# A change to a kernel

A Trainium2 kernel in raw Bass. Each change is traced through the code before it is run; then its result is given, and at the end why.

## The inputs

The reference program's inputs, by name, type and shape:

~~~text
L0_attn_x: float32 [2, 2048, 128]
L0_attn_time_decay: float32 [128]
L0_attn_time_first: float32 [128]
L0_attn_time_shift: float32 [1, 1, 128]
L0_attn_Wk: float32 [128, 128]
L0_attn_Wv: float32 [128, 128]
L0_attn_Wr: float32 [128, 128]
L0_attn_Wck: float32 [512, 128]
L0_attn_Wcv: float32 [128, 512]
L0_attn_Wcr: float32 [128, 128]
L0_attn_ln1_w: float32 [128]
L0_attn_ln1_b: float32 [128]
L0_attn_ln2_w: float32 [128]
L0_attn_ln2_b: float32 [128]
L0_ffn_w1_w: float32 [512, 128]
L0_ffn_w1_s: float32 [512]
L0_ffn_w2_w: float32 [512, 128]
L0_ffn_w2_s: float32 [512]
L0_ffn_h1_w: float32 [512, 512]
L0_ffn_h1_s: float32 [512]
L0_ffn_h2_w: float32 [512, 512]
L0_ffn_h2_s: float32 [512]
L0_ffn_w3_w: float32 [128, 512]
L0_ffn_w3_s: float32 [128]
L1_attn_W_in: float32 [128, 512]
L1_attn_conv_w: float32 [4, 1, 256]
L1_attn_conv_b: float32 [256]
L1_attn_W_x: float32 [256, 96]
L1_attn_W_dt: float32 [64, 256]
L1_attn_b_dt: float32 [256]
L1_attn_A_log: float32 [256, 16]
L1_attn_D: float32 [256]
L1_attn_W_out: float32 [256, 128]
L1_ffn_gate_w: float32 [128, 8]
L1_ffn_gate_b: float32 [8]
L1_ffn_w1: float32 [8, 128, 512]
L1_ffn_w3: float32 [8, 128, 512]
L1_ffn_w2: float32 [8, 512, 128]
~~~

## The kernel

This version passes the check below. Parts that the changes do not touch are left out, as marked.

~~~python
from contextlib import ExitStack, contextmanager
import concourse.bass as bass
from concourse import mybir
F32 = mybir.dt.float32
BF16 = mybir.dt.bfloat16
F16 = mybir.dt.float16
ALU = mybir.AluOpType
ACT = mybir.ActivationFunctionType
AX = mybir.AxisListType
P = 128
B = 2
T = 2048
N = 512
NT = T // N
# ... lines 15 to 17 left out
CB = INTER // P
DST = 16
DTR = 64
TAPS = 4
E = 8
EPS = 1e-5
# ... lines 24 to 30 stand in the diff
    ("time_first", 1), ("time_shift", 1), ("ln1_w", 1), ("ln1_b", 1), ("ln2_w", 1), ("ln2_b", 1),
    ("w1_s", FC), ("w2_s", FC), ("h1_s", FC), ("h2_s", FC), ("w3_s", 1),
    ("conv_w", TAPS * CB), ("conv_b", CB), ("b_dt", CB), ("D", CB), ("A_log", CB * DST), ("gate_b", E),
):
    VECS[_name] = NV
    NV += _count
SSM_NAMES = ("logA wsum wmean wcentred carry0 centred squared variance logs rstd normed halo conv parked projected gates "
# ... lines 38 to 44 stand in the diff
    with ctx:
        def sb(name, shape, dt=F32, scope=ctx):
            return scope.enter_context(nc.sbuf_tensor(name, shape, dt))
        def sem(name):
            return ctx.enter_context(nc.semaphore(name))
        X = sb("X", [P, B, T])
# ... lines 51 to 53 left out
        sel = sb("sel", [3 * 2 * DST, 2 * DST, P], BF16)
        ssmw = sb("ssmw", [P, 2 * INTER + CB * (DTR + 6 * DST) + CB * P])
# ... lines 56 to 59 left out
        gatew = sb("gatew", [P, E])
# ... lines 61 to 64 left out
        att_loaded, ffn_loaded, ssm_loaded, gate_loaded = (
            sem(n) for n in ("att_loaded", "ffn_loaded", "ssm_loaded", "gate_loaded"))
        x_loaded = sem("x_loaded")
        smalls_ready = sem("smalls_ready")
        def ds(t, extra=0, size=N):
            return bass.ds(t * N + extra, size)
# ... lines 71 to 75 left out
        with ExitStack() as mem12:
            XA = sb("XA", [P, B, T], scope=mem12)
# ... lines 78 to 109 left out
        G.moe_hi = sb("moe_hi", [P, PIECES, 2 * FFN], F16)
        G.scored = sb("scored", [P, SCORED * N // P * E])
        G.moe_lo = sb("moe_lo", [P, PIECES, 2 * FFN], F16)
# ... lines 113 to 119 left out
def finish(nc, ctx, src, outT):
    done = ctx.enter_context(nc.semaphore("out_done"))
# ... lines 122 to 134 left out
def phase_time_mix(nc, G):
    vec, X, XA, G2, col, ds = G.vec, G.X, G.XA, G.G2, G.col, G.ds
    mem = ExitStack()
    with mem:
        def sb(name, shape, dt=F32):
            return mem.enter_context(nc.sbuf_tensor(name, shape, dt))
# ... lines 141 to 160 left out
        R = [mem.enter_context(nc.psum_tensor(f"pR1_{b}", [P, N], F32)) for b in range(B)]
# ... lines 162 to 164 left out
        S = mem.enter_context(semaphores_of_phase(nc, "tm_", names))
        block = mem.enter_context(nc.Block())
        def at(t, b):
            return t * B + (b + 1)
        @block.sync
        def _(sp):
            sp.dma_start(X[:, 0, 0:N], G.xT[:, 0, 0:N]).then_inc(S["x_row0"], 16)
            sp.dma_start(X[:, 1, 0:N], G.xT[:, 1, 0:N]).then_inc(S["x_row1"], 16)
            sp.wait_ge(S["x_row1"], 16)
            sp.dma_start(X[:, :, N:2 * N], G.xT[:, :, N:2 * N]).then_inc(G.x_loaded, 16)
            with sp.Fori(2, NT) as t:
                sp.wait_ge(G.x_loaded, t * 16 - 16)
                sp.dma_start(X[:, :, ds(t)], G.xT[:, :, ds(t)]).then_inc(G.x_loaded, 16)
# ... lines 178 to 185 left out
        def _(pe):
            def keep_busy(count):
                for _ in range(count):
                    nc.tensor.matmul(K[0][:], sq[:, 0, 0:P], sq[:, 0, :], start=True, stop=True)
            def centre(t):
                if t >= 1:
                    pe.wait_ge(G.x_loaded, t * 16)
                for b in range(B):
# ... lines 194 to 199 left out
                    nc.tensor.matmul(C[b][:], G.centre, X[:, b, ds(t)], start=True, stop=True).then_inc(S["centred"], 1)
# ... lines 201 to 233 left out
            def ln2_centre(t):
                for b in range(B):
# ... lines 236 to 239 left out
                    nc.tensor.matmul(C[b][:], G.centre, XA[:, b, ds(t)], start=True, stop=True).then_inc(S["centred2"], 1)
# ... lines 241 to 541 left out
def phase_ffn(nc, G):
    vec, X, XA, G2, col, ds = G.vec, G.X, G.XA, G.G2, G.col, G.ds
# ... lines 544 to 546 left out
    with mem:
        def sb(name, shape, dt=F32):
            return mem.enter_context(nc.sbuf_tensor(name, shape, dt))
        scaled = sb("scaled2", [P, B, N])
# ... lines 551 to 581 left out
        R = [mem.enter_context(nc.psum_tensor(f"pR2_{i}", [P, N], F32)) for i in range(4)]
# ... lines 583 to 593 left out
        S = mem.enter_context(semaphores_of_phase(nc, "ffn_", names))
        block = mem.enter_context(nc.Block())
        def at(t, b):
            return t * B + (b + 1)
        def nth(t, b, f):
            return t * (B * FC) + (b * FC + f + 1)
        GROUPS = 2 * B * FC
# ... lines 601 to 613 left out
        def _(pe):
# ... lines 615 to 703 left out
            def body(t, first, last_):
# ... lines 705 to 723 left out
                for g in range(GROUPS):
                    layer, b, o = group(g)
                    hi, lo, ready, up = ((A_hi, A_lo, S["hidden_low"], S["up1"]), (B_hi, B_lo, S["gelu1_low"], S["up2"]))[layer]
# ... lines 727 to 779 left out
        def _(act):
# ... lines 781 to 862 left out
            def body(t, first, last_):
# ... lines 864 to 879 left out
                for g in range(GROUPS):
                    layer, b, o = group(g)
                    scales, up, done, low_before, low = (
# ... lines 883 to 947 left out
        def _(dve):
# ... lines 949 to 960 left out
            def mixing(t, rows_):
# ... lines 962 to 966 left out
                for b in rows_:
                    dve.wait_ge(S["tsg"], at(t, b))
                    nc.vector.scalar_tensor_tensor(out=mix[:, b, :], in0=G2[:, b, ds(t, 1)], scalar=G.one_m_ts,
                                                   in1=tsg[:, b, :], op0=ALU.mult, op1=ALU.add).then_inc(S["mixed"], 1)
# ... lines 971 to 988 left out
            def gated(t, b):
                dve.wait_ge(S["values"], at(t, b))
                dve.wait_ge(S["gate"], at(t, b))
                nc.vector.scalar_tensor_tensor(out=rc[:, b, :], in0=rc[:, b, :], scalar=1.0, in1=Y[b][:],
                                               op0=ALU.add, op1=ALU.mult).then_inc(S["gated"], 1)
            def residual(t, b):
                dve.wait_ge(S["gated"], at(t, b))
                nc.vector.scalar_tensor_tensor(out=z[:, b, :], in0=rc[:, b, :], scalar=0.5 / (WS * KS),
                                               in1=XA[:, b, ds(t)], op0=ALU.mult, op1=ALU.add).then_inc(S["residual"], 1)
# ... lines 998 to 1127 left out
            nc.vector.tensor_tensor(G.xn3[:, TAPS - 1:], R[0][:], mix[:, 0, :], ALU.mult).then_inc(G.ssm["normed"], 1)
# ... lines 1129 to 1144 left out
def is_last(t, b):
    return isinstance(t, int) and t == NT - 1 and b == B - 1
# ... lines 1147 to 1150 left out
def wait_past(engine, semaphore, count):
    if not isinstance(count, int) or count > 0:
        engine.wait_ge(semaphore, count)
def phase_ssm(nc, G):
    vec, X, col, ds = G.vec, G.X, G.col, G.ds
    mem = ExitStack()
    BC = 2 * DST
    LAG = 3
    RING = 4
    with mem:
        def sb(name, shape, dt=F32):
            return mem.enter_context(nc.sbuf_tensor(name, shape, dt))
# ... lines 1163 to 1169 left out
        sgate = [G.sgate3, sb("sgate3_1", [P, CB, N])]
        scaled = sb("scaled3", [P, B, N])
        ygate = sb("ygate3", [P, CB, N])
        tsb = sb("tsb3", [DTR, B, N])
        split = sb("split3", [3 * BC, B, N], BF16)
# ... lines 1175 to 1178 left out
        hs = sb("hs3", [P, RING, CB, N])
        skip = sb("skip3", [P, CB, P])
        csb = sb("csb3", [P, RING, 1, N])
        prod = sb("prod3", [P, RING, CB, N])
        carry = sb("carry3", [P, B, DST, CB])
        raw = sb("raw3", [P, 2, 2 * FFN])
        YB = [mem.enter_context(nc.psum_tensor(f"pY3_{c}", [P, N], F32)) for c in range(CB)]
        DD = mem.enter_context(nc.psum_tensor("pD3", [P, 2 * CB, N], F32))
        c_rows = nc.dram_tensor("ssm_c", (NT * B, DST, N), F32, kind="Internal").ap()
        Q = [mem.enter_context(nc.psum_tensor(f"pQ3_{i}", [P, N], F32)) for i in range(2)]
        S = G.ssm
        block = mem.enter_context(nc.Block())
        def at(t, b):
            return t * B + (b + 1)
        def chunk(t, b, c, of=CB):
            return t * (B * of) + (b * of + c + 1)
        def state(t, b, n):
            return t * (B * DST) + (b * DST + n + 1)
        def slot(b, n):
            return (b * DST + n) % RING
        def slot_before(t, b, n):
            return state(t, b, n) - RING
# ... lines 1201 to 1204 left out
        def landed(t, b, n):
            return 16 * (t * (B * DST // RING) + (b * DST + n) // RING + 1)
# ... lines 1207 to 1215 left out
        def _(sp):
            sp.dma_start(G.gatew[:, :], G.gate_w).then_inc(G.gate_loaded, 16)
# ... lines 1218 to 1223 left out
            def rows_out(t, b):
                sp.wait_ge(S["whole"], at(t, b))
                sp.dma_start(c_rows[t * B + b, :, :], rest[3 * BC - DST:3 * BC, b, :]).then_inc(S["c_out"], 16)
            def spread_C(t, b, n):
                if n == 0:
                    sp.wait_ge(S["c_out"], 16 * at(t, b))
                wait_past(sp, S["prod"], slot_before(t, b, n))
                sp.dma_start(csb[:, slot(b, n), 0, :], c_rows[t * B + b, n:n + 1, :].to_broadcast([P, N]))\
                  .then_inc(S[f"c_in{n % RING}"], 16)
# ... lines 1233 to 1246 left out
        def _(pe):
            def prep(t, b, step):
                if step == 0:
                    wait_past(pe, S["relu"], chunk(t, b, 0) - 1)
                    wait_past(pe, S["scaledC"], at(t, b) - 3)
                    nc.tensor.matmul(Q[0][:], G.centre, X[:, b, ds(t)], start=True, stop=True)\
                      .then_inc(S["centred"], 1)
                elif step == 1:
                    pe.wait_ge(S["squared"], at(t, b))
                    wait_past(pe, S["logC"], at(t, b) - 3)
                    nc.tensor.matmul(Q[1][:], G.ones, sq[:, b, :], start=True, stop=True).then_inc(S["variance"], 1)
                elif step in (2, 3, 4, 5):
                    c, half_ = divmod(step - 2, 2)
                    if step == 2:
                        pe.wait_ge(S["normed"], at(t, b))
# ... lines 1262 to 1279 left out
                elif step == 9:
                    pe.wait_ge(S["ts_in"], at(t, b))
                    pe.wait_ge(S["whole"], at(t, b))
                    for c in range(CB):
                        nc.tensor.matmul(Q[c][:], G.dtw[:, c * P:(c + 1) * P], tsb[:, b, :],
                                         start=True, stop=True).then_inc(S["dt_in"], 1)
            def next_stage(n):
                i, step = divmod(n, 2)
                if step == 0:
                    pe.wait_ge(S["addedC"], i + 1)
                    if i == 0:
                        pe.wait_ge(S["relu"], NT * B * CB)
                        pe.wait_ge(S["scaledC"], NT * B - 2)
# ... lines 1293 to 1300 stand in the diff
                    pe.wait_ge(S["next_squared"], i + 1)
                    if i >= 1:
# ... lines 1303 to 1321 stand in the diff
                    for c in range(CB):
                        last = nc.tensor.matmul(Q[0][:], G.wout[:, c, :], ygate[:, c, :],
                                                start=c == 0, stop=c == CB - 1)
                    last.then_inc(S["down"], 1)
                elif step == 1:
                    pe.wait_ge(S["squaredC"], at(t, b))
                    nc.tensor.matmul(Q[1][:], G.ones, sq[:, b, :], start=True, stop=True)\
                      .then_inc(S["varianceC"], 1)
            def keep_busy(count):
                for _ in range(count):
# ... lines 1332 to 1339 stand in the diff
                    last = nc.tensor.matmul(YB[c][:], G.ident, prod[:, slot(b, n), c, :],
                                            start=n == 0, stop=n == DST - 1)
                last.then_inc(S["acc"], 1)
            def skip_product(b):
                for c in range(CB):
                    nc.tensor.matmul(YB[c][:], skip[:, c, :], h[b][:, c, :], start=False, stop=False)
            def body(t, b):
                for n in range(DST):
                    if n == 0:
                        pe.wait_ge(S["split3"], at(t, b))
                    wait_past(pe, S["scan"], state(t, b, n) - 2)
                    nc.tensor.matmul(bcastB(n), G.sel[:, n, :], split[:, b, :], start=True, stop=True)\
                      .then_inc(S["bcastB"], 1)
                    if n < LAG and not is_first(t, b):
                        accumulate(*before(t, b), DST - LAG + n)
                    if not is_last(t, b) and n in PE_PREP:
# ... lines 1356 to 1363 stand in the diff
                        accumulate(t, b, n - LAG)
# ... lines 1365 to 1373 stand in the diff
            for c in range(CB):
                nc.tensor.matmul(YB[c][:], G.dtw[:, c * P:(c + 1) * P], tsb[:, 0, :], start=True, stop=True)\
                  .then_inc(S["dt_in"], 1)
            keep_busy(20).then_inc(S["warm"], 1)
            pe.wait_ge(S["skips"], CB)
            pe.wait_ge(S["relu"], CB)
# ... lines 1380 to 1389 stand in the diff
                act.wait_ge(variance, at(t, b))
                nc.scalar.activation(lnv[:, b, :], Q[1][:], ACT.Ln, bias=G.eps_c).then_inc(log, 1)
                act.wait_ge(log, at(t, b))
                nc.scalar.activation(rstd[:, b, :], lnv[:, b, :], ACT.Exp, scale=-0.5).then_inc(done, 1)
            def prep(t, b, step):
                if step == 0:
                    act.wait_ge(S["centred"], at(t, b))
                    nc.scalar.activation(sq[:, b, :], Q[0][:], ACT.Square).then_inc(S["squared"], 1)
                elif step == 1:
                    inverse_root(S["variance"], S["logs"], S["rstd"], t, b)
                elif step in (2, 3):
                    c = step - 2
                    act.wait_ge(S["conv"], chunk(t, b, c))
                    wait_past(act, S["ygated"], at(t, b) - B)
                    nc.scalar.activation(h[b][:, c, :], Q[c][:], ACT.Identity, bias=col("conv_b", c))\
                      .then_inc(S["parked"], 1)
                elif step == 4:
                    act.wait_ge(S["parked"], chunk(t, b, CB - 1))
                    nc.scalar.activation(h[b][:, :, :], h[b][:, :, :], ACT.Silu).then_inc(S["h"], 1)
                    for c in range(CB):
                        act.wait_ge(S["projected"], chunk(t, b, c))
                        nc.scalar.activation(sgate[b][:, c, :], Q[c][:], ACT.Silu).then_inc(S["gates"], 1)
                    act.preload_act_table_set("natural_log_exp_and_others")
                elif step == 5:
                    act.wait_ge(S["xproj"], chunk(t, b, 0))
                    wait_past(act, S["bcastB"], state(t, b, 0) - 1 - DST)
                    nc.scalar.activation(split[:, b, :], Q[1][0:3 * BC, :], ACT.Copy).then_inc(S["split1"], 1)
                    nc.scalar.activation(rest[:, b, :], Q[1][0:3 * BC, :], ACT.Copy).then_inc(S["whole"], 1)
                elif step == 6:
                    act.wait_ge(S["xproj"], chunk(t, b, 1))
                    nc.scalar.activation(tsb[:, b, :], Q[0][0:DTR, :], ACT.Copy).then_inc(S["ts_in"], 1)
                elif step == 7:
                    for c in range(CB):
                        act.wait_ge(S["dt_in"], chunk(t, b, c))
                        wait_past(act, S["dBu"], state(t, b, 0) - 1 - DST)
# ... lines 1425 to 1428 left out
                elif step == 8:
                    act.wait_ge(S["magnitude"], chunk(t, b, CB - 1))
                    nc.scalar.activation(dtu[:, b, :, :], dtu[:, b, :, :], ACT.Exp, scale=-1.0).then_inc(S["expm"], 1)
                    if not is_first(t, b):
                        act.wait_ge(S["rest1"], at(t, b))
                        nc.scalar.activation(split[0:2 * BC, b, :], rest[0:2 * BC, b, :], ACT.Copy).then_inc(S["split2"], 1)
# ... lines 1435 to 1437 left out
            def next_stage(n):
                i, step = divmod(n, 2)
                if step == 0:
                    act.wait_ge(S["next_centred"], i + 1)
                    if i == 0:
                        act.wait_ge(S["split3"], NT * B)
                        act.wait_ge(S["c_out"], 16 * NT * B)
                        act.wait_ge(S["scaledC"], NT * B - 2)
                    if i >= 2:
                        act.wait_ge(S["next_normed"], i - 1)
                        act.wait_ge(S["ygated"], NT * B - 1)
                    nc.scalar.activation(sq[:, i % 2, :], Q[0][:], ACT.Square).then_inc(S["next_squared"], 1)
                    nc.scalar.activation(G.normed[i], Q[0][:], ACT.Copy).then_inc(S["next_parked"], 1)
                else:
                    act.wait_ge(S["next_variance"], i + 1)
# ... lines 1453 to 1463 stand in the diff
                    for c in range(CB):
                        nc.scalar.activation(h[b][:, c, :], YB[c][:], ACT.Copy).then_inc(S["y"], 1)
                elif step == 0:
                    if is_final(t):
                        act.wait_ge(S["next_normed"], EARLY)
                    act.wait_ge(S["split3"], prepared(t, b))
                    act.wait_ge(S["c_out"], 16 * prepared(t, b))
                    act.wait_ge(S["down"], at(t, b))
                    nc.scalar.activation(sq[:, b, :], Q[0][:], ACT.Square).then_inc(S["squaredC"], 1)
                elif step == 1:
                    inverse_root(S["varianceC"], S["logC"], S["rstdC"], t, b)
            def decay(t, b, n):
                wait_past(act, S["scan"], slot_before(t, b, n))
# ... lines 1477 to 1480 left out
            def body(t, b):
                for n in range(DST):
# ... lines 1483 to 1485 left out
                    if n + 1 < DST:
                        decay(t, b, n + 1)
                    if not is_first(t, b) and n == 2:
                        tail(*before(t, b), 2)
                    if not is_last(t, b) and n in ACT_PREP:
# ... lines 1491 to 1498 stand in the diff
                        split_weights(t, b, (2, 7).index(n))
            def split_weights(t, b, k):
                act.wait_ge(S[f"w_in{k}"], at(t, b) * 16)
# ... lines 1502 to 1508 stand in the diff
                                 vec[:, VECS["A_log"]:VECS["A_log"] + CB * DST], ACT.Exp).then_inc(S["logA"], 1)
            act.wait_ge(S["xproj"], 1)
            nc.scalar.activation(tsb[:, 0, :], Q[0][0:DTR, :], ACT.Copy).then_inc(S["ts_in"], 1)
            act.wait_ge(S["xproj"], 2)
            nc.scalar.activation(split[:, 0, :], Q[1][0:3 * BC, :], ACT.Copy).then_inc(S["split1"], 1)
            nc.scalar.activation(rest[:, 0, :], Q[1][0:3 * BC, :], ACT.Copy).then_inc(S["whole"], 1)
            for c in range(CB):
                act.wait_ge(S["dt_in"], c + 1)
                nc.scalar.activation(dtu[:, 0, c, :], YB[c][:], ACT.Abs, bias=col("b_dt", c)).then_inc(S["magnitude"], 1)
            prep(0, 0, 8)
# ... lines 1519 to 1526 stand in the diff
                if step == 0:
                    pool.wait_ge(S["whole"], at(t, b))
                    nc.gpsimd.tensor_tensor(rest[0:2 * BC, b, :], rest[0:2 * BC, b, :], split[0:2 * BC, b, :], ALU.subtract)\
                      .then_inc(S["rest1"], 1)
                elif step == 1:
                    pool.wait_ge(S["split2"], at(t, b))
                    nc.gpsimd.tensor_tensor(split[0:BC, b, :], rest[0:BC, b, :], split[0:BC, b, :], ALU.subtract)\
                      .then_inc(S["split3"], 1)
                elif step == 2:
                    pool.wait_ge(S["log1p"], at(t, b))
                    nc.gpsimd.tensor_tensor(dt[:, b, :, :], dt[:, b, :, :], dtu[:, b, :, :], ALU.add)\
# ... lines 1538 to 1542 left out
            def tail(t, b, step):
                if step == 0:
                    pool.wait_ge(S["y"], chunk(t, b, CB - 1))
                    wait_past(pool, S["down"], at(t, b) - 1)
                    nc.gpsimd.tensor_tensor(ygate[:, :, :], h[b][:, :, :], sgate[b][:, :, :], ALU.mult)\
                      .then_inc(S["ygated"], 1)
                elif step == 1:
                    pool.wait_ge(S["scaledC"], at(t, b))
                    nc.gpsimd.tensor_tensor(X[:, b, ds(t)], X[:, b, ds(t)], scaled[:, b, :], ALU.add)\
                      .then_inc(S["addedC"], 1)
            def next_normalise(i):
                pool.wait_ge(S["next_parked"], i + 1)
                pool.wait_ge(S["next_rstd"], i + 1)
                nc.gpsimd.tensor_tensor(G.normed[i], G.normed[i], sq[:, i % 2, :], ALU.mult).then_inc(S["next_normed"], 1)
            def keep(t, b, n):
# ... lines 1558 to 1570 stand in the diff
                        next_normalise(n // 2 - 1)
                    if not is_first(t, b) and n in (2, 15):
                        tail(*before(t, b), (2, 15).index(n))
                    if splits(t) and n in (4, 8):
                        split_weights(t, b, (4, 8).index(n))
            def split_weights(t, b, k):
                pool.wait_ge(S["w_scaled"], 2 * at(t, b) - 1 + k)
                nc.gpsimd.tensor_tensor(G.moe_lo[:, piece(t, b, k), :].rearrange("p a m -> p (a m)"), raw[:, k, :],
# ... lines 1579 to 1586 stand in the diff
                dve.wait_ge(S["rstd"], at(t, b))
                if not is_start(t):
                    nc.vector.tensor_copy(xn[b][:, 0:TAPS - 1], xn[b][:, N:N + TAPS - 1]).then_inc(S["halo"], 1)
                    dve.wait_ge(S["halo"], at(t, b) - B)
                nc.vector.tensor_tensor(xn[b][:, TAPS - 1:], Q[0][:], rstd[:, b, :], ALU.mult)\
                  .then_inc(S["normed"], 1)
            def tail(t, b, step):
                if step == 0:
                    dve.wait_ge(S["rstdC"], at(t, b))
                    wait_past(dve, S["addedC"], at(t, b) - B)
                    nc.vector.tensor_tensor(scaled[:, b, :], Q[0][:], rstd[:, b, :], ALU.mult)\
                      .then_inc(S["scaledC"], 1)
            def scan(t, b, n):
                dve.wait_ge(S["dBu"], state(t, b, n))
                dve.wait_ge(S["dA"], state(t, b, n))
                wait_past(dve, S["prod"], slot_before(t, b, n))
                wait_past(dve, S["kept"], slot_before(t, b, n))
# ... lines 1604 to 1607 left out
                last.then_inc(S["scan"], 1)
            def body(t, b):
                for n in range(DST):
                    if n == 0:
                        dve.wait_ge(S["dtu"], at(t, b))
                    dve.wait_ge(S["bcastB"], state(t, b, n))
                    if is_first(t, b) and n == 1:
                        dve.wait_ge(S["warm"], 1)
                    wait_past(dve, S["scan"], state(t, b, n) - 2)
# ... lines 1617 to 1633 left out
            nc.vector.tensor_reduce(wsum[:, :], G.wout, AX.X, ALU.add).then_inc(S["wsum"], 1)
# ... lines 1635 to 1644 left out
            nc.vector.tensor_copy(split[0:2 * BC, 0, :], rest[0:2 * BC, 0, :]).then_inc(S["split2"], 1)
            dve.wait_ge(S["split2"], 1)
            nc.vector.tensor_tensor(split[0:BC, 0, :], rest[0:BC, 0, :], split[0:BC, 0, :], ALU.subtract)\
              .then_inc(S["split3"], 1)
            for c in range(CB):
                dve.wait_ge(S["magnitude"], c + 1)
                nc.vector.tensor_scalar(dt[:, 0, c, :], YB[c][:], col("b_dt", c), 0.0, ALU.add, ALU.max)\
                  .then_inc(S["relu"], 1)
            dve.wait_ge(S["relu"], CB)
            dve.wait_ge(S["log1p"], 1)
            nc.vector.tensor_tensor(dt[:, 0, :, :], dt[:, 0, :, :], dtu[:, 0, :, :], ALU.add).then_inc(S["dt"], 1)
# ... lines 1656 to 1662 stand in the diff
    TC = N // P
    GROUPS = NT * B
    CHUNKS = GROUPS * TC
    PAIRS = 2 * CHUNKS
    ROWS = 2 * P
    TILES = (PAIRS * P + E * (ROWS - 1)) // ROWS
# ... lines 1669 to 1671 left out
    PP = PAIRS // PARTS
    QUARTERS = 4
# ... lines 1674 to 1680 left out
    with mem:
        def sb(name, shape, dt=F32):
            return mem.enter_context(nc.sbuf_tensor(name, shape, dt))
# ... lines 1684 to 1697 left out
        keep = sb("keep4", [P, E, CHUNKS], F16)
# ... lines 1699 to 1738 left out
        x16 = sb("x16_4", [P, 2, 2, ROWS], F16)
# ... lines 1740 to 1751 left out
        scaled = sq
        total = sb("total4", [P, 4, TC, P])
        normed = G.normed[:EARLY] + [total[:, i, :, :].rearrange("p j d -> p (j d)") for i in range(GROUPS - EARLY)]
        sums = sb("sums4", [P, CHUNKS])
        minus = sb("minus4", [P, CHUNKS])
        var = sb("var4", [P, CHUNKS])
        scale = sb("scale4", [P, CHUNKS])
        R1 = mem.enter_context(nc.psum_tensor("pR1_4", [P, 2, N], F32))
        R3 = mem.enter_context(nc.psum_tensor("pR3_4", [P, UPS, N], F32))
        XG = mem.enter_context(nc.psum_tensor("pX4", [P, N], F32))
        Y = mem.enter_context(nc.psum_tensor("pY4", [P, 2, N], F32))
        turns = [w.rearrange("p b n -> p (b n)").rearrange("p (j m) -> p j m", j=TC) for w in (R3[:, 0:2, :], Y[:, :, :])]
        xn_hi = hid_hi
        spreads = [R3[:, UPS - 1, :], Y[:, 1, :]]
        scores = XG[:, 0:CHUNKS * E].rearrange("p (c e) -> p e c", e=E)
        spare_bank = R3[:, UPS - 1, :]
        rank = spare_bank[:, 0:E * CHUNKS].rearrange("p (e c) -> p e c", e=E)
        counts = R1[:, 0, 0:E]
        col_p, lane_p = R1[:, 1, 0:PAIRS], R1[:, 1, PAIRS:2 * PAIRS]
        listed_soon, listed_late = Y[:, 0, 0:2 * SOON], Y[:, 1, 0:2 * LATE]
        names = ("lanes lanes_in consts "
                 "centred squared variance logs rstd normed xn_high scores turned rows_out rows_in0 rows_in1 rows_in2 rows_in3 "
                 "logits best1 equal1 code1 first1 picks1 masked best2 equal2 code2 first2 picks2 gap ratio logs2 share squared_share "
                 "chosen so_far ranked counted grid tiles_of tiles_to tiles_from place placed pos pos_i col_i col_h col_p low_h "
                 "past expert_f expert hot_col hot_part hot_pair hot_low listed row_f empty second from_f to source "
                 "gathered0 gathered1 gathered2 gathered3 gathered4 gathered5 gathered6 gathered7 scattered0 scattered1 scattered2 scattered3 x_turned x_in up silus hidden hid_high hid_low down y_out "
                 "back0 back1 back2 back3 back4 back5 back6 back7 summed minus squaredC weighted logC rstdC scale scaledC scaledD turnedC addedC stored").split()
        S = mem.enter_context(semaphores_of_phase(nc, "moe_", names))
        block = mem.enter_context(nc.Block())
        def tile_of(i):
            return i % B, ds(i // B)
# ... lines 1783 to 1787 left out
        def _(sp):
# ... lines 1789 to 1797 left out
            for i in range(GROUPS):
                b, t = tile_of(i)
                sp.wait_ge(S["addedC"], i + 1)
                sp.dma_start(G.outT[:, b, t], X[:, b, t]).then_inc(S["stored"], 16)
            sp.wait_ge(S["stored"], GROUPS * 16)
        @block.tensor
        def _(pe):
# ... lines 1805 to 1808 left out
            def centre(i):
                b, t = tile_of(i)
                nc.tensor.matmul(R1[:, i % 2, :], G.centre, X[:, b, t], start=True, stop=True).then_inc(S["centred"], 1)
# ... lines 1812 to 1815 left out
            def score(i):
                if late(i) >= 0:
                    pe.wait_ge(S["normed"], late(i) + 1)
# ... lines 1819 to 1823 left out
            def turn(i):
                pe.wait_ge(S["xn_high"], i + 1)
                if i == 1:
                    pe.wait_ge(S["logs"], GROUPS - EARLY)
# ... lines 1828 to 1838 left out
            pe.wait_ge(G.gate_loaded, 16)
# ... lines 1840 to 1854 left out
            nc.tensor.matmul(spare_bank[:, 0:E * CHUNKS], ones16[:, :], flat_so_far, start=False, stop=True)\
# ... lines 1856 to 1859 left out
            for q in range(PARTS):
                pe.wait_ge(S["hot_part"], 1)
                pe.wait_ge(S["hot_pair"], 1)
                pe.wait_ge(S["hot_low"], q + 1)
                for k in range(q * PP, (q + 1) * PP):
# ... lines 1865 to 1877 stand in the diff
                    pe.wait_ge(S["x_in"], i)
                for w in range(2):
                    for r in range(2):
                        last = nc.tensor.matmul(XG[:, (2 * w + r) * P:(2 * w + r + 1) * P],
                                                g[:, i % GR, r, w * P:(w + 1) * P], ident16[:, :], start=True, stop=True)
                last.then_inc(S["x_turned"], 1)
            def of_expert(w, e, m):
                return w[:, bass.ds(e, 1), m].rearrange("p a m -> p (a m)")
            def up(n, e):
                i, u = divmod(n, 2)
                if u == 0:
                    pe.wait_ge(S["x_in"], i + 1)
# ... lines 1890 to 1898 left out
                last.then_inc(S["up"], 1)
            def down(n, e):
# ... lines 1901 to 1913 left out
                                                start=False, stop=u == 1 and h == 1 and r == 1)
                last.then_inc(S["down"], 1)
            def expert_of(i):
                return pe.value_load(expert[0:1, i:i + 1], min_val=0, max_val=E - 1)
# ... lines 1918 to 1926 stand in the diff
                if n >= LAG:
                    down(n - LAG, es[(n - LAG) // 2])
            for n in range(UNITS - LAG, UNITS):
                down(n, es[n // 2])
            for i in range(GROUPS):
                if i < MOST:
                    pe.wait_ge(S["scaledC"], i + 1)
                else:
                    pe.wait_ge(S["scaledD"], i - MOST + 1)
                if i >= 2:
                    pe.wait_ge(S["addedC"], i - 1)
# ... lines 1938 to 1942 left out
        def _(act):
            def square(i):
                act.wait_ge(S["centred"], late(i) + 1)
                nc.scalar.activation(sq[:, i % 2, :], R1[:, i % 2, :], ACT.Square).then_inc(S["squared"], 1)
# ... lines 1947 to 1951 left out
            def high(i):
                if late(i) >= 0:
                    act.wait_ge(S["normed"], late(i) + 1)
                if i >= HR:
                    act.wait_ge(S["turned"], i - HR + 1)
                nc.scalar.activation(xn_hi[:, i % HR, :], normed[i], ACT.Copy).then_inc(S["xn_high"], 1)
            def put_rows(i):
# ... lines 1959 to 1961 left out
                nc.scalar.activation(xt[i % XR], turns[i % 2], ACT.Copy).then_inc(S["rows_out"], 1)
# ... lines 1963 to 1988 left out
            def hid_high(n):
                act.wait_ge(S["hidden"], n + 1)
                if n >= HR:
                    act.wait_ge(S["down"], n - HR + 1)
                nc.scalar.activation(hid_hi[:, n % HR, :], R3[:, n % UPS, :], ACT.Copy).then_inc(S["hid_high"], 1)
            def put_y(i):
                act.wait_ge(S["down"], 2 * i + 2)
# ... lines 1996 to 1999 left out
            for n in range(UNITS):
                i, u = divmod(n, 2)
                act.wait_ge(S["up"], n + 1)
                if n >= 2:
                    act.wait_ge(S["hidden"], n - 1)
                nc.scalar.activation(silu[:, u, :], R1[:, u, :], ACT.Silu, scale=1.0 / WS).then_inc(S["silus"], 1)
# ... lines 2006 to 2032 left out
        def _(pool):
            nc.gpsimd.iota(lanes[:, :], [[1, P]], base=0, channel_multiplier=0)
            nc.gpsimd.iota(part[:, :], [[0, 1]], base=0, channel_multiplier=1)
            nc.gpsimd.iota(spare[:, :], [[P, COLS]], base=P * PAIRS + PAIRS, channel_multiplier=1).then_inc(S["lanes"], 1)
            def gather(i):
                if i >= GR:
                    pool.wait_ge(S["x_turned"], i - GR + 1)
# ... lines 2040 to 2066 left out
            for i in range(MOST):
# ... lines 2068 to 2078 left out
                last.then_inc(S["scaledC"], 1)
        @block.vector
        def _(dve):
# ... lines 2082 to 2097 left out
            nc.vector.tensor_scalar(part_f[:, :], part_f[:, :], 1.0, None, ALU.add).then_inc(S["lanes_in"], 1)
            def normalise(i):
                dve.wait_ge(S["rstd"], late(i) + 1)
                nc.vector.tensor_tensor(normed[i], R1[:, i % 2, :], rstd[:, i % 2, :], ALU.mult)\
                  .then_inc(S["normed"], 1)
# ... lines 2103 to 2111 left out
            nc.vector.tensor_tensor(logits[:, :, 0:soon], G.scored[:, :].rearrange("p (c e) -> p e c", e=E),
                                    gate_b[:, :, 0:soon], ALU.add).then_inc(S["logits"], 1)
            dve.wait_ge(S["scores"], GROUPS - SCORED)
# ... lines 2115 to 2117 left out
            nc.vector.tensor_reduce(best[:, 0, :], last_expert(logits[:, :, :]), AX.X, ALU.max).then_inc(S["best1"], 1)
# ... lines 2119 to 2124 left out
            nc.vector.tensor_reduce(first[:, :], last_expert(equal[:, :, :]), AX.X, ALU.max).then_inc(S["first1"], 1)
# ... lines 2126 to 2129 left out
            nc.vector.scalar_tensor_tensor(out=logits[:, :, :], in0=picks[:, 0, :, :], scalar=-BIG, in1=logits[:, :, :],
                                           op0=ALU.mult, op1=ALU.add).then_inc(S["masked"], 1)
            dve.wait_ge(S["masked"], 1)
            nc.vector.tensor_reduce(best[:, 1, :], last_expert(logits[:, :, :]), AX.X, ALU.max).then_inc(S["best2"], 1)
# ... lines 2134 to 2140 left out
            nc.vector.tensor_reduce(first[:, :], last_expert(equal[:, :, :]), AX.X, ALU.max).then_inc(S["first2"], 1)
# ... lines 2142 to 2158 left out
            nc.vector.tensor_reduce(tiles_of[:, :], grid[:, :, :], AX.X, ALU.add).then_inc(S["tiles_of"], 1)
# ... lines 2160 to 2184 left out
            nc.vector.tensor_copy(col_p, col_i[:, :]).then_inc(S["col_p"], 1)
            nc.vector.tensor_copy(lane_p, lane_f[:, 0:PAIRS]).then_inc(S["col_p"], 1)
            dve.wait_ge(S["col_h"], 1)
            nc.vector.scalar_tensor_tensor(out=low_h[:, :], in0=col_h[:, :], scalar=-float(P), in1=pos[:, :],
                                           op0=ALU.mult, op1=ALU.add).then_inc(S["low_h"], 1)
# ... lines 2190 to 2208 left out
            def sources(listed, c, n):
                dve.wait_ge(S["listed"], n + 1)
# ... lines 2211 to 2217 left out
                nc.vector.scalar_tensor_tensor(out=from_f[:, c], in0=by_part, scalar=float(CHUNKS), in1=row_f[:, c],
                                               op0=ALU.mult, op1=ALU.add).then_inc(S["from_f"], 1)
                dve.wait_ge(S["from_f"], 2 * n + 1)
                nc.vector.scalar_tensor_tensor(out=from_f[:, c], in0=from_f[:, c], scalar=-float(CHUNKS), in1=second[:, c],
                                               op0=ALU.add, op1=ALU.add).then_inc(S["from_f"], 1)
                dve.wait_ge(S["from_f"], 2 * n + 2)
                nc.vector.tensor_scalar(source[:, c], from_f[:, c], 0.0, None, ALU.max).then_inc(S["source"], 1)
            def targets(listed, c, n):
                by_part = listed[:, 0:c.stop - c.start]
                nc.vector.scalar_tensor_tensor(out=empty[:, c], in0=by_part, scalar=0.0, in1=spare_f[:, c],
                                               op0=ALU.is_equal, op1=ALU.mult).then_inc(S["empty"], 1)
                nc.vector.scalar_tensor_tensor(out=row_f[:, c], in0=by_part, scalar=float(PAIRS), in1=row_f[:, c],
                                               op0=ALU.mult, op1=ALU.add).then_inc(S["row_f"], 1)
                dve.wait_ge(S["empty"], n + 1)
# ... lines 2232 to 2237 stand in the diff
            nc.vector.tensor_tensor(past[:, :, :], tiles_to[0:1, :].unsqueeze(1).to_broadcast([1, TILES, E]),
                                    lane_f[0:1, 0:TILES].unsqueeze(2).to_broadcast([1, TILES, E]), ALU.is_le)\
              .then_inc(S["past"], 1)
            dve.wait_ge(S["past"], 1)
            nc.vector.tensor_reduce(expert_f[:, :], past[:, :, :], AX.X, ALU.add).then_inc(S["expert_f"], 1)
            dve.wait_ge(S["expert_f"], 1)
# ... lines 2244 to 2249 stand in the diff
            sources(listed_late, slice(SOON, COLS), 1)
# ... lines 2251 to 2269 stand in the diff
                nc.vector.scalar_tensor_tensor(out=R3[:, n % UPS, :], in0=R3[:, n % UPS, :], scalar=1.0 / WS,
                                               in1=silu[:, u, :], op0=ALU.mult, op1=ALU.mult).then_inc(S["hidden"], 1)
                if u == 0 and i + 1 < TILES:
                    take_x(i + 1)
# ... lines 2274 to 2276 left out
            def add_up(i):
                dve.wait_ge(S[f"back{i}"], 16)
                if i >= 4:
                    dve.wait_ge(S["scaledC"], i - 3)
# ... lines 2281 to 2303 left out
            def add_out(i):
                b, t = tile_of(i)
                dve.wait_ge(S["turnedC"], i + 1)
                nc.vector.tensor_tensor(X[:, b, t], X[:, b, t], R1[:, i % 2, :], ALU.add).then_inc(S["addedC"], 1)
# ... lines 2308 to 2373 left out
~~~

## The check

Each version is built for the chip and then run in the instruction-level simulator with its race detector on. The run must end, and the outputs must be finite and agree with the reference within bounds. A version can fail by a data race, a semaphore race, a deadlock, NaN or inf, wrong values, a read of memory that it has not written, or a refusal by the build. The simulator fills memory that was never written with NaN and refuses most reads of bytes that still belong to an earlier tile. The race detector takes semaphore waits and drains, with what follows from them, as order. Queue order serves between TensorE's matmuls and transposes, except in the row-tile case below; on another engine it does not order a compute instruction's write after an earlier compute instruction's read, whatever the distance. It also counts as data races, when nothing orders them, two engines on one PSUM bank and 32-partition quadrant, reads included; two matmuls from different row tiles of one tiling mode into one bank and quadrant; and two Pool instructions in which different Q7 cores both read or both write the same 16 partitions, the cores being counted from each operand's start partition. A wait on an engine's compute instruction covers its earlier compute instructions. Most reads of SBUF or PSUM bytes last written under another tensor's name are refused, padding included.

## Change 1, to the kernel above

~~~diff
--- before.py
+++ after.py
@@ -24,7 +24,7 @@
 WS = 64.0
 PIECES = E + E // 2
 EARLY = 6
-SCORED = 3
+SCORED = 5
 VECS = {}
 NV = 0
 for _name, _count in (
@@ -38,7 +38,7 @@
          "h xproj ts_in split1 whole rest1 split2 split3 dt_in magnitude expm log1p relu "
          "dt dtu bcastB c_out c_in0 c_in1 c_in2 c_in3 warm dA dBu scan kept prod acc y ygated skips "
          "down squaredC varianceC logC rstdC scaledC addedC w_in0 w_in1 w_high w_scaled w_low "
-         "next_centred next_squared next_parked next_variance next_logs next_rstd next_normed next_scores next_scored").split()
+         "next_centred next_squared next_parked next_variance next_logs next_rstd next_normed next_scores next_scored prod_last").split()
 def build(nc, xT, vecs, att_w, cv_w, tern_w, hid_w, w3_w, ssm_w, dt_w, moe_w13, moe_w2, gate_w, consts, selectors, iota_c, outT,
           last_phase=4):
     ctx = ExitStack()
@@ -1293,8 +1293,6 @@
                     else:
                         pe.wait_ge(S["next_parked"], i)
                         pe.wait_ge(S["next_squared"], i)
-                    if i >= 4:
-                        pe.wait_ge(S["next_scored"], i - 3)
                     nc.tensor.matmul(Q[0][:], G.centre, X[:, i % B, (i // B) * N:(i // B + 1) * N], start=True, stop=True)\
                       .then_inc(S["next_centred"], 1)
                 else:
@@ -1303,19 +1301,9 @@
                         pe.wait_ge(S["next_logs"], i)
                     nc.tensor.matmul(Q[1][:], G.ones, sq[:, i % 2, :], start=True, stop=True)\
                       .then_inc(S["next_variance"], 1)
-            def next_score(i):
-                pe.wait_ge(S["next_normed"], i + 1)
-                pe.wait_ge(S["next_parked"], min(i + 4, EARLY))
-                pe.wait_ge(S["next_squared"], min(i + 4, EARLY))
-                for j in range(N // P):
-                    last = nc.tensor.matmul(Q[0][:, j * E:(j + 1) * E], G.normed[i][:, j * P:(j + 1) * P], G.gatew[:, :],
-                                            start=True, stop=True)
-                last.then_inc(S["next_scores"], 1)
             def tail(t, b, step):
                 if is_final(t):
                     pe.wait_ge((S["next_parked"], S["next_logs"])[step], EARLY)
-                    if step == 0:
-                        pe.wait_ge(S["next_scored"], SCORED)
                 if step == 0:
                     pe.wait_ge(S["relu"], prepared(t, b) * CB)
                     pe.wait_ge(S["ygated"], at(t, b))
@@ -1332,8 +1320,18 @@
                     last = nc.tensor.matmul(DD[:, CB, :], G.sel[:, 0, :], G.sel[:, 0:4, :].rearrange("p n m -> p (n m)"),
                                             start=True, stop=True)
                 return last
+            def next_score(i):
+                pe.wait_ge(S["next_normed"], i + 1)
+                for j in range(N // P):
+                    c = i * N // P + j
+                    last = nc.tensor.matmul(DD[:, 0, c * E:(c + 1) * E], G.normed[i][:, j * P:(j + 1) * P], G.gatew[:, :],
+                                            start=True, stop=True)
+                last.then_inc(S["next_scores"], 1)
             def accumulate(t, b, n):
-                pe.wait_ge(S["prod"], state(t, b, n))
+                if is_last(t, b) and n == DST - 1:
+                    pe.wait_ge(S["prod_last"], 1)
+                else:
+                    pe.wait_ge(S["prod"], state(t, b, n))
                 if n == 0:
                     wait_past(pe, S["y"], chunk(t, b, 0) - 1)
                 for c in range(CB):
@@ -1356,8 +1354,6 @@
                         prep(*after(t, b), PE_PREP.index(n))
                     if is_last(t, b) and n < 2 * EARLY:
                         next_stage(n)
-                    if is_last(t, b) and n in SCORE_AT:
-                        next_score(SCORE_AT.index(n))
                     if not is_first(t, b) and n in PE_TAIL:
                         tail(*before(t, b), PE_TAIL.index(n))
                     if n >= LAG:
@@ -1365,9 +1361,7 @@
                     if n == SKIP_AFTER:
                         skip_product(b)
             PE_PREP, PE_TAIL, SKIP_AFTER = (0, 1, 2, 3, 4, 5, 6, 8, 9, 10), (12, 14), 7
-            SCORE_AT = tuple(range(7, 7 + 2 * SCORED, 2))
             pe.wait_ge(G.ssm_loaded, 48)
-            pe.wait_ge(G.gate_loaded, 16)
             prep(0, 0, 8)
             prep(0, 0, 7)
             pe.wait_ge(S["ts_in"], 1)
@@ -1380,10 +1374,14 @@
             tiles(pe, body)
             for n in range(DST - LAG, DST):
                 accumulate(NT - 1, B - 1, n)
-            keep_busy(10)
-            for step in range(2):
-                tail(NT - 1, B - 1, step)
-                keep_busy((3, 10)[step])
+            pe.wait_ge(G.gate_loaded, 16)
+            for i in (0, 1):
+                next_score(i)
+            tail(NT - 1, B - 1, 0)
+            next_score(2)
+            tail(NT - 1, B - 1, 1)
+            for i in range(3, SCORED):
+                next_score(i)
         @block.scalar
         def _(act):
             def inverse_root(variance, log, done, t, b):
@@ -1453,11 +1451,6 @@
                     nc.scalar.activation(sq[:, i % 2, :], Q[1][:], ACT.Ln, bias=G.eps_c).then_inc(S["next_logs"], 1)
                     act.wait_ge(S["next_logs"], i + 1)
                     nc.scalar.activation(sq[:, i % 2, :], sq[:, i % 2, :], ACT.Exp, scale=-0.5).then_inc(S["next_rstd"], 1)
-            def next_score(i):
-                act.wait_ge(S["next_scores"], i + 1)
-                each = N // P * E
-                nc.scalar.activation(G.scored[:, i * each:(i + 1) * each], Q[0][:, 0:each], ACT.Copy)\
-                  .then_inc(S["next_scored"], 1)
             def tail(t, b, step):
                 if step == 2:
                     act.wait_ge(S["acc"], state(t, b, DST - 1))
@@ -1491,8 +1484,6 @@
                         prep(*after(t, b), ACT_PREP.index(n))
                     if is_last(t, b) and n < 2 * EARLY:
                         next_stage(n)
-                    if is_last(t, b) and n in SCORE_AT:
-                        next_score(SCORE_AT.index(n))
                     if not is_first(t, b) and n in ACT_TAIL:
                         tail(*before(t, b), ACT_TAIL.index(n))
                     if splits(t) and n in (2, 7):
@@ -1502,7 +1493,6 @@
                 nc.scalar.activation(G.moe_hi[:, piece(t, b, k), :].rearrange("p a m -> p (a m)"), raw[:, k, :], ACT.Copy,
                                      scale=WS).then_inc(S["w_high"], 1)
                 nc.scalar.activation(raw[:, k, :], raw[:, k, :], ACT.Copy, scale=WS).then_inc(S["w_scaled"], 1)
-            SCORE_AT = tuple(range(7, 7 + 2 * SCORED, 2))
             ACT_PREP, ACT_TAIL = (0, 1, 4, 5, 6, 8, 9, 10, 11, 12), (13, 14)
             act.preload_act_table_set("natural_log_exp_and_others")
             nc.scalar.activation(negA[:, :, :].rearrange("p c n -> p (c n)"),
@@ -1519,8 +1509,10 @@
             prep(0, 0, 9)
             act.wait_ge(S["carry0"], 3)
             tiles(act, body)
-            for step in (2, 0, 1):
+            for step in (0, 1):
                 tail(NT - 1, B - 1, step)
+            act.wait_ge(S["next_scores"], SCORED)
+            nc.scalar.activation(G.scored[:, :], DD[:, 0, 0:SCORED * N // P * E], ACT.Copy).then_inc(S["next_scored"], 1)
         @block.gpsimd
         def _(pool):
             def prep(t, b, step):
@@ -1558,13 +1550,14 @@
                 nc.gpsimd.tensor_copy(carry[:, b, n, :], hs[:, slot(b, n), :, N - 1]).then_inc(S["kept"], 1)
             def body(t, b):
                 for n in range(DST):
-                    pool.wait_ge(S["scan"], state(t, b, n))
-                    pool.wait_ge(S[f"c_in{n % RING}"], landed(t, b, n))
-                    wait_past(pool, S["acc"], slot_before(t, b, n))
-                    nc.gpsimd.tensor_tensor(prod[:, slot(b, n), :, :], hs[:, slot(b, n), :, :],
-                                            csb[:, slot(b, n), :, :].to_broadcast([P, CB, N]), ALU.mult)\
-                      .then_inc(S["prod"], 1)
-                    keep(t, b, n)
+                    if not (is_last(t, b) and n == DST - 1):
+                        pool.wait_ge(S["scan"], state(t, b, n))
+                        pool.wait_ge(S[f"c_in{n % RING}"], landed(t, b, n))
+                        wait_past(pool, S["acc"], slot_before(t, b, n))
+                        nc.gpsimd.tensor_tensor(prod[:, slot(b, n), :, :], hs[:, slot(b, n), :, :],
+                                                csb[:, slot(b, n), :, :].to_broadcast([P, CB, N]), ALU.mult)\
+                          .then_inc(S["prod"], 1)
+                        keep(t, b, n)
                     if not is_last(t, b) and n in (8, 11, 12, 13):
                         prep(*after(t, b), (8, 11, 12, 13).index(n))
                     if is_last(t, b) and n % 2 == 0 and 0 < n <= 2 * EARLY:
@@ -1579,8 +1572,6 @@
                                         G.moe_hi[:, piece(t, b, k), :].rearrange("p a m -> p (a m)"), ALU.subtract)\
                   .then_inc(S["w_low"], 1)
             tiles(pool, body)
-            for step in range(2):
-                tail(NT - 1, B - 1, step)
         @block.vector
         def _(dve):
             def prep(t, b):
@@ -1656,7 +1647,20 @@
             dve.wait_ge(S["dt"], 1)
             nc.vector.tensor_tensor(dtu[:, 0, :, :], dt[:, 0, :, :], h[0][:, :, :], ALU.mult).then_inc(S["dtu"], 1)
             tiles(dve, body)
-            tail(NT - 1, B - 1, 0)
+            t, b, n = NT - 1, B - 1, DST - 1
+            dve.wait_ge(S["scan"], state(t, b, n))
+            dve.wait_ge(S[f"c_in{n % RING}"], landed(t, b, n))
+            dve.wait_ge(S["acc"], slot_before(t, b, n))
+            nc.vector.tensor_tensor(prod[:, slot(b, n), :, :], hs[:, slot(b, n), :, :],
+                                    csb[:, slot(b, n), :, :].to_broadcast([P, CB, N]), ALU.mult).then_inc(S["prod_last"], 1)
+            dve.wait_ge(S["acc"], state(t, b, n))
+            dve.wait_ge(S["down"], at(t, b) - 1)
+            for c in range(CB):
+                last = nc.vector.tensor_tensor(ygate[:, c, :], YB[c][:], sgate[b][:, c, :], ALU.mult)
+            last.then_inc(S["ygated"], 1)
+            tail(t, b, 0)
+            dve.wait_ge(S["scaledC"], at(t, b))
+            nc.vector.tensor_tensor(X[:, b, ds(t)], X[:, b, ds(t)], scaled[:, b, :], ALU.add).then_inc(S["addedC"], 1)
 def phase_moe(nc, G):
     vec, X, ds = G.vec, G.X, G.ds
     mem = ExitStack()
@@ -1865,13 +1869,14 @@
                     last = nc.tensor.matmul(listed_soon, low_hot[:, k, :], hot_soon[:, k, 1:3, :].rearrange("p w c -> p (w c)"),
                                             start=k == 0, stop=k == PAIRS - 1)
             last.then_inc(S["listed"], 1)
-            for q in range(QUARTERS):
+            def list_late(q):
                 pe.wait_ge(S["hot_part"], q + 2)
                 pe.wait_ge(S["hot_pair"], q + 2)
                 for k in range(q * QP, (q + 1) * QP):
                     last = nc.tensor.matmul(listed_late, low_hot[:, k, :], hot_late[:, k, 1:3, :].rearrange("p w c -> p (w c)"),
                                             start=k == 0, stop=k == PAIRS - 1)
-            last.then_inc(S["listed"], 1)
+                if q == QUARTERS - 1:
+                    last.then_inc(S["listed"], 1)
             def x_turn(i):
                 pe.wait_ge(S[f"gathered{i % GR}"], 32 * (i // GR + 1))
                 if i >= 1:
@@ -1918,9 +1923,15 @@
             pe.wait_ge(S["expert"], 1)
             es = {0: expert_of(0)}
             x_turn(0)
+            list_late(0)
             for n in range(UNITS):
                 i, u = divmod(n, 2)
                 up(n, es[i])
+                if n == 0:
+                    list_late(1)
+                if n == 1:
+                    list_late(2)
+                    list_late(3)
                 if u == 0 and i + 1 < TILES:
                     es[i + 1] = expert_of(i + 1)
                     x_turn(i + 1)
@@ -2232,6 +2243,12 @@
                 dve.wait_ge(S["row_f"], 2 * n + 2)
                 nc.vector.scalar_tensor_tensor(out=to[:, c], in0=row_f[:, c], scalar=-float(PAIRS), in1=empty[:, c],
                                                op0=ALU.add, op1=ALU.add).then_inc(S["to"], 1)
+            def take_x(i):
+                dve.wait_ge(S["x_turned"], i + 1)
+                if i >= 2:
+                    dve.wait_ge(S["up"], 2 * i - 2)
+                nc.vector.tensor_copy(x16[:, i % 2, :, :].rearrange("p w s -> p (w s)"), XG[:, :])\
+                  .then_inc(S["x_in"], 1)
             sources(listed_soon, slice(0, SOON), 0)
             dve.wait_ge(S["col_p"], 2)
             column(hot_late, slice(0, QP), SOON, LATE, col_p)
@@ -2244,6 +2261,8 @@
             nc.vector.tensor_scalar(expert[:, :], expert_f[:, :], float(E - 1), None, ALU.min).then_inc(S["expert"], 1)
             for q in range(1, QUARTERS):
                 column(hot_late, slice(q * QP, (q + 1) * QP), SOON, LATE, col_p)
+                if q == 2:
+                    take_x(0)
                 pair(hot_late, slice((q - 1) * QP, q * QP), LATE, q + 1, lane_p)
             pair(hot_late, slice((QUARTERS - 1) * QP, PAIRS), LATE, QUARTERS + 1, lane_p)
             targets(listed_soon, slice(0, SOON), 0)
@@ -2251,19 +2270,12 @@
             targets(listed_late, slice(SOON, COLS), 1)
             dve.wait_ge(S["share"], 1)
             nc.vector.tensor_tensor(squared_share[:, :], share[:, :], share[:, :], ALU.mult).then_inc(S["squared_share"], 1)
-            def take_x(i):
-                dve.wait_ge(S["x_turned"], i + 1)
-                if i >= 2:
-                    dve.wait_ge(S["up"], 2 * i - 2)
-                nc.vector.tensor_copy(x16[:, i % 2, :, :].rearrange("p w s -> p (w s)"), XG[:, :])\
-                  .then_inc(S["x_in"], 1)
             def hid_low_part(n):
                 dve.wait_ge(S["hid_high"], n + 1)
                 if n >= HR:
                     dve.wait_ge(S["down"], n - HR + 1)
                 nc.vector.tensor_tensor(hid_lo[:, n % HR, :], R3[:, n % UPS, :], hid_hi[:, n % HR, :], ALU.subtract)\
                   .then_inc(S["hid_low"], 1)
-            take_x(0)
             for n in range(UNITS):
                 i, u = divmod(n, 2)
                 dve.wait_ge(S["silus"], n + 1)
~~~

### Trace

1. Hunks in order.
- SCORED 3 to 5: `G.scored` becomes [P, 5·4·8 = 160] fp32, 256 bytes more per partition.
- New semaphore `prod_last`.
- PE `next_stage` loses the `next_scored` wait. The old `next_score` into Q[0] goes, and so does the `next_scored` wait in PE `tail`.
- New PE `next_score` writes `DD[:, 0, c*E:(c+1)*E]`. `accumulate` waits on `prod_last` for the last state.
- The PE ending drops `keep_busy`, moves the `gate_loaded` wait, and interleaves scores with the tails.
- ACT loses `next_score` and `tail(NT-1, B-1, 2)`, and gains one copy from `DD[:, 0, 0:160]` to `G.scored`.
- Pool skips the product and `keep` for state (3,1,15) and loses both final tails.
- DVE takes the last product, the last `ygate` from YB, and the last add into X.
- MoE: `list_late(q)` is spread among `up`/`down`, and `take_x(0)` moves earlier on DVE.

2. Numbers. NT=4, B=2, DST=16, RING=4. DD has 2·CB banks, YB has CB and Q has 2, so eight banks give CB=2. For the last state: state=128, slot=31%4=3, slot_before=124, at(3,1)=8, landed=16·(24+7+1)=512.

3. Last product on DVE. It writes `prod[:,3]` after `acc >= 124`, the previous reader of that slot. Pool's write for state 124 precedes that accumulate. It reads `hs[:,3]` after `scan >= 128` and `csb[:,3]` after `c_in3 >= 512`. All operands are in SBUF and start at partition 0. `prod` now ends at 127. The remaining printed waits on it are `accumulate` up to 127 and `slot_before` up to 124, so all are met. `kept` also ends at 127 against waits up to 124. `prod_last` has one increment and one waiter.

4. PE scores into DD bank 0. Who used the bank last? It holds `bcastB` or the DVE's dBu buffers; lines 1201 to 1204 and 1617 to 1633 are left out. Every such use feeds the scans. PE passes `prod_last >= 1`, which follows `scan >= 128` on DVE, and a wait on a DVE instruction covers its earlier ones. ACT's decay for state 128 is covered through `dA`. The 20 matmuls write disjoint 8-column pieces with `start=True`. The Trainium skill, PSUM — Partial Sum Buffer, states that a first matmul clears bits and not data, so the pieces survive. ACT reads only after `next_scores >= 5`, and with `keep_busy` gone no PE write follows. The name is pD3 on both sides. `next_normed` reaches 6 at Pool n=12, which covers the waits 1 to 5. `gate_loaded` is waited on before the first printed read of `gatew`.

5. Removed waits on Q[0]. `next_scored` protected ACT's score reads of Q[0], and those reads no longer exist. The old `next_score` also waited on `next_parked` and `next_squared`. `next_stage` and `tail` carry their own waits on both.

6. `ygate` on DVE. It reads YB[c] after `acc >= 128`. It writes `ygate` after `down >= 7`, the read by the (3,0) down matmuls, which followed Pool's seventh `ygated`. The old path was YB copied into `h`, then multiplied by `sgate`, so the value is the same. ACT's earlier YB read for (3,0) precedes `accumulate(3,1,0)` through `y >= chunk(3,1,0)-1 = 14`. `y` ends at 14, and the waiters for 16 were in the removed Pool tail. `sgate[1]` was written in ACT prep step 4, before later ACT work that the scans wait on through `dA`. One PSUM input per instruction is legal.

7. Semaphores with two incrementing engines. Can `ygated` reach 8 in another order? Pool gives 1 to 7, and DVE's increment follows `down >= 7`, which follows `ygated >= 7`, so the order is fixed. ACT's `ygated >= 7` in `next_stage` (i≥2) is met only by Pool's seventh.

8. `addedC`. Pool's seventh increment is `tail(3,0,1)` at n=15 of body (3,1), after `scaledC >= 7`. That line stays outside the new `if`. DVE's eighth follows `scaledC >= 8`. DVE `tail(3,1,0)` waits on `rstdC >= 8` and `addedC >= 8-2 = 6`, which does not name the seventh. Is the seventh ordered before DVE's increment by another chain? Before the change, the removed Pool `tail(3,1,0)` raised `ygated` to 8 after Pool's n=15 work, and Pool made both increments. Now DVE waits on `scan`, `c_in3`, `acc`, `down`, `rstdC` and `scaledC`. The latest Pool events behind these are `prod` 127 at n=14 and `next_normed` 6 at n=12, both before the n=15 add. The two increments are therefore unordered. Is any wait ambiguous? Printed waits on `addedC` are PE `next_stage` with i+1 ≤ 6 and DVE with at−2 ≤ 6. The sixth increment precedes DVE's through that very wait. No printed wait asks for 7 or 8, so each value waited for has one possible source.

9. Data of the unordered Pool add. Pool writes `X[:,0,ds(3)]` and reads `scaled[:,0]`. DVE's tail writes `scaled[:,1]` and `X[:,1,ds(3)]`, which are disjoint. DVE's add reads `scaled[:,1]` after its own `scaledC >= 8`. `X[:,1,ds(3)]` was read by the PE centre matmul in prep, long before `scan` 128. `next_stage` reads X groups 0 to 5 only, that is t ≤ 2. The MoE phase starts after the end of the Block, a boundary unchanged by the diff.

10. ACT ending. `tail(3,1,0)` reads Q[0] after `down >= 8` and writes `sq[:,1]` after `next_normed >= 6`. DVE reads Q[0] after `rstdC >= 8`, so the bank is never shared. The wait on `acc` in step 2 is gone. `sq[:,1]` was last read by PE for variance 6, which is covered via `next_rstd` and `next_normed`. Cycle test: PE acc 125 to 127, DVE product, PE acc 128, DVE `ygate`, PE `down`, ACT square, PE variance, ACT root, DVE scale. The chain runs forward.

11. `listed_late` in Y bank 1 across `up` and `down`. Order on PE: x_turn(0), late(0), up(0), late(1), x_turn(1), possibly down, up(1), late(2), late(3), down. `down(n-LAG)` comes after the list calls in each trip. `up` writes R1 and R3, and `x_turn` writes XG, so neither clears Y1's bits. With LAG ≥ 1 the first `down` follows late(3). It handles tile 0, and its Y bank and waits are in lines 1901 to 1913, left out, as is MoE's LAG. DVE reads `listed_late` in `sources` and `targets` before its unit loop. Any `down` needs `hid_high`, which waits on `hidden`, raised only inside that loop, so the PE write follows those reads.

12. MoE deadlock test. `take_x(0)` needs x_turn(0), which needs `expert` (already raised) and gather 0, fed by `sources(listed_soon)` earlier on DVE. late(0) needs `hot_pair >= 2`, from the q=1 `pair`, which precedes `take_x(0)`. up(0) needs `x_in >= 1`. x_turn(1) needs `x_in >= 1` and gather 1. If gather 1 needed late sources there would be a cycle, but SOON and the gather lines are left out. up(1) has u=1, and its waits are in lines 1890 to 1898, also left out. A wait on `hidden` there would block late(2), while DVE waits for `listed >= 2`. up(1) uses R1[:,1] and the second R3 slot, both fresh for n=1. R1[:,1] also holds `col_p` and `lane_p`, which DVE reads in `column` and `pair`.

13. That last point needs testing. Before the change, up(1) followed the wait `hot_pair >= 5` in the late list, which covered all DVE reads of R1 bank 1. Now up(1) runs before late(2) and late(3). PE has waited only for `hot_part >= 3`, `hot_pair >= 3` and `x_in >= 1`. ACT reads `R1[:, u, :]` after `up >= n+1`, so up(1) writes R1[:,1]. DVE still has `column` q=3 reading `col_p` and the `pair` calls 4 and 5 reading `lane_p` after those increments. No printed wait orders them before the matmul. This is a PE write against DVE reads of the same bank and bytes.

14. Weighing. The SSM changes close. Weighing. The forecast is a data race on R1 bank 1.

Verdict before the run: it fails with a data race (chance of passing: 10 in 100).

### Result

The version failed with a data race.

~~~text
PsumBankConflict: PSUM bank conflict (core 0): PE WRITE(pR1_4) and the earlier DVE READ(pR1_4) both use PSUM bank 1, partitions 0-31, and nothing orders them: the earlier instruction is DVE instruction #1040 and engine PE is only synchronized with DVE instructions through #1037.
Prior Instruction I-16015 : DVE TensorTensor wait:S[moe_hot_col]>=5 out=[dt.float16@room4_set+20316:[[23168, 128], [186, 16], [1, 62]]] in=[dt.float16@room4_set+20192:[[23168, 128], [186, 16], [1, 62]], dt.float32@pR1_4_set+624:[[1024, 128], [1, 16], [0, 62]]] op=AluOpType.mult  update:S[moe_hot_pair]++1
Current Instruction I-7918 :  PE Matmult out=[dt.float32@pR1_4_set+512:[[1024, 128], [1, 256]]] in=[dt.float16@x16_4_set:[[1024, 128], [1, 256]], dt.float16@moe_hi_set:R[PE_tmp_7916][[12288, 128], [1, 128]]] start_tensor_calc=True stop_tensor_calc=False tile_size=(128, 128) tile_position=(0, 0) 
~~~

## Trying a fix

Step 13 found this fault. PE's matmul at pR1_4+512 is up(1); DVE #1040 is a `pair` reading `lane_p` at +624 and raising `moe_hot_pair`. PE is ordered only through #1037. The repair must put `list_late(3)`'s wait `hot_pair >= 5` before up(1).

~~~diff
--- before.py
+++ after.py
@@ -1927,10 +1927,10 @@
             for n in range(UNITS):
                 i, u = divmod(n, 2)
+                if n == 1:
+                    list_late(2)
+                    list_late(3)
                 up(n, es[i])
                 if n == 0:
                     list_late(1)
-                if n == 1:
-                    list_late(2)
-                    list_late(3)
                 if u == 0 and i + 1 < TILES:
                     es[i + 1] = expert_of(i + 1)
~~~

Up(1) now follows `hot_pair >= 5` and `hot_part >= 5`, which cover every DVE read of `col_p` and `lane_p`. Up(0) and x_turn(1) still run between quarters, so the interleaving stays. DVE raises `hot_pair`, and ACT raises `hot_part` behind `hot_col`, after `take_x(0)` without needing up(1), so no printed cycle appears. The left-out gather order, or a buffer in room4 shared with the SiLU output, could still hide a second fault; that is the main risk. Chance of passing: 82 in 100.

The patched version passed the check.

The run confirms that placing `list_late(2)` and `list_late(3)` ahead of `up(1)` cures the race; the patched version was not run on a chip. The word "must" in the try is too strict: keeping `col_p` and `lane_p` out of the bank that `up(1)` writes would also remove the conflict. The patch gives up part of the interleaving: quarters 2 and 3 no longer follow `up(1)`, while `up(0)` and `x_turn(1)` still run between the quarters. The forecast's worries about the gather order and room4 rested on left-out lines, and the check met no such fault.

## Why change 1 failed

Before the change all four late quarters ran before the unit loop, so `pe.wait_ge(S["hot_pair"], q + 2)` had reached 5 before any `up`.

The Trainium skill, PSUM — Partial Sum Buffer, gives the deciding rule: two engines on one bank and quadrant need a semaphore between them. It reports status 1004 and wrong reads. Here the matmul also overwrites `lane_p`, so a chip would be harmed whenever `up(1)` starts before those reads end (not run).

The trace in hindsight. Step 13 decided it with the right cause.

False words:
- Step 5, "`tail` carry their own waits on both": PE `tail` waits on `next_parked` and `next_logs`, not `next_squared`.
- Step 10, "last read by PE for variance 6": the last reader of `sq[:, 1]` is Pool's `next_normalise(5)`, covered by `next_normed >= 6`.
- Step 12, "both fresh for n=1": R1[:,1] still held `col_p` and `lane_p`; step 13 corrected this.

Steps 4, 11 and 12 rested on left-out lines; the message confirms that `up(1)` writes R1 bank 1. The patched version keeps step 8's unordered `addedC` increments and the early `take_x(0)` of step 12, so neither fails the check.

To carry over. When a block of matmuls is deferred into a later loop, list the semaphore values its waits used to reach before that loop began. Check every buffer and every PSUM bank that the loop's first trips use against the accesses that another engine may still be making there, through views under other names too.
